# A change to a kernel

A Trainium2 kernel in raw Bass. Each change is traced through the code before it is run; then its result is given, and at the end why.

## The inputs

From the reference program:

~~~python
kernel_name = 'mk_early_fusion_d1_tok_img1024_r4_9fe0ab'
~~~

The reference program's inputs, by name, type and shape:

~~~text
x: float32 [64, 3, 224, 224]
txt: float32 [64, 32, 256]
L0_tok_W_embed: float32 [768, 256]
L0_tok_b_embed: float32 [256]
L0_tok_pos_embed: float32 [1, 196, 256]
L0_attn_Wq: float32 [256, 256]
L0_attn_Wk: float32 [256, 256]
L0_attn_Wv: float32 [256, 256]
L0_attn_Wo: float32 [256, 256]
L0_attn_bo: float32 [256]
L0_ffn_w_up: float32 [1024, 256]
L0_ffn_w_down: float32 [256, 1024]
~~~

## The kernel

This version passes the check below. Parts that the changes do not touch are left out, as marked.

~~~python
from contextlib import ExitStack
import numpy as np
import concourse.bass as bass
from concourse import mybir
ALU = mybir.AluOpType
ACT = mybir.ActivationFunctionType
AX = mybir.AxisListType
F32 = mybir.dt.float32
F32R = mybir.dt.float32r
F16 = mybir.dt.float16
BF16 = mybir.dt.bfloat16
B, C, SIDE, PATCH = 64, 3, 224, 16
NS = SIDE // PATCH
NPATCH = NS * NS
TXT = 32
S = NPATCH + TXT
R = S // 2
RP1 = NPATCH - R
D, H, HD, FF = 256, 16, 16, 1024
NPAIR = B // 2
T2 = 2 * S
TP = 2 * NPATCH
PROWS = 2 * C * NS
PCOLS = PATCH * SIDE
NFF = FF // 128
NXG = [(0, 5), (5, 10), (10, 14)]
VW = 2 * HD
Q4 = 4
SW = S + R
# ... lines 30 to 36 stand in the diff
PER = {"pix": 6, "emb": 2, "up": 8, "o": 2, "ht": 2, "xt": 2, "qk": 4, "v": 2, "ss": 1,
       "dn": 2, "x2t": 2, "mt": 2}
LAG = {"pix": 0, "emb": 0, "ht": 0, "xt": 0, "qk": 0, "v": 1, "o": 3, "x2t": 3, "up": 3,
       "ss": 3, "dn": 3}
MTLAG = (1, 2)
def lag(name, k):
    return MTLAG[k] if name == "mt" else LAG[name]
NDENSE = len(DENSE)
assert NDENSE % 3 == 0
def build(nc, x, txt, w_embed, b_embed, pos, wqkvo, bo, w_upT, w_downT, out):
    with ExitStack() as ctx:
# ... lines 48 to 55 left out
        posb = sb("posb", [R, 2, D], F32)
        borow = sb("borow", [R, D], F32)
        we = [sb("we_hi", [128, 6, D], F32R), sb("we_lo", [128, 6, D], F32R)]
        wa = [sb("wa_hi", [128, 4, 2, D], F32R), sb("wa_lo", [128, 4, 2, D], F32R)]
        wup = sb("wup", [128, 2, FF], BF16)
        wdn = sb("wdn", [128, NFF, D], BF16)
        tern = sb("tern", [128, 8], F32)
        pix = sb("pix", [PROWS, PCOLS], F32)
        pT = [sb("pT_hi", [128, 2, 2 * C * NPATCH], F32R), sb("pT_lo", [128, 2, 2 * C * NPATCH], F32R)]
        hT = sb("hT", [128, 2, TP], F32)
        h = sb("h", [128, 4, 4 * D], F32)
        st1 = sb("st1", [R, 4, 6], F32)
        mv1 = sb("mv1", [R, 4, 2], F32)
        rstd1 = sb("rstd1", [R, 4], F32)
        ve1 = sb("ve1", [R, 4], F32)
        exps = sb("exps", [R, 2, 4], F32)
        aT = [sb("aT_hi", [128, 2, T2], F32R), sb("aT_lo", [128, 2, T2], F32R)]
        ct = [sb("ct_hi", [128, 2, T2], F32R), sb("ct_lo", [128, 2, T2], F32R)]
# ... lines 74 to 86 left out
        rs = sb("rs", [128, 2, S], F32)
        cx = sb("cx", [128, 2, T2], F32)
        raw = sb("raw", [128, 2, 2, S], F32)
        xn = sb("xn", [R, 4 * D], F32)
        st2 = sb("st2", [R, 4, 6], F32)
        mv2 = sb("mv2", [R, 4, 2], F32)
        nb1 = sb("nb1", [R, 4], F32)
# ... lines 94 to 108 left out
        brow = xn[:, 0:D]
        dense = ctx.enter_context(nc.psum_tensor("dense", [128, 3, 512], F32))
        score = ctx.enter_context(nc.psum_tensor("score", [128, 4, 512], F32))
        pvps = ctx.enter_context(nc.psum_tensor("pvps", [128, 512], F32))
# ... lines 113 to 116 left out
        pe = {n: sem("pe_" + n) for n in ["pix", "emb", "ht", "xt", "qk", "v", "s", "st", "pv", "mt",
                                          "o", "x2t", "up", "ss", "dn", "init"]}
        a = {n: sem("a_" + n) for n in ["ro", "pix", "emb", "xt", "q", "v0", "exp", "mt", "raw",
                                        "ct", "x2t", "gelu", "sq", "w", "xn", "xn2"]}
        v = {n: sem("v_" + n) for n in ["pix", "h", "st1", "mv1", "nb", "ve1", "ve2", "rm2", "sc2", "rms", "cx", "xt", "km",
                                        "max", "m0", "mr", "m1", "m2", "rs", "ones", "ct", "h2", "st2",
                                        "mv2", "nb2", "x2t", "gl", "accl", "ss", "fin", "w"]}
        p = {n: sem("p_" + n) for n in ["mask", "gl", "bo", "rstd1", "pw2", "acc", "ss", "w"]}
        def began(pair):
            return not isinstance(pair, int) or pair >= 0
        def count(per, pair, k):
            return (min(pair, NPAIR - 1) if isinstance(pair, int) else pair) * per + k
        def apart(eng):
            eng.sem_inc(s_apart, 1)
        released = {"pix": v["pix"], "emb": a["emb"], "ht": v["h"], "xt": v["xt"],
                    "v": a["v0"], "o": v["h2"], "x2t": v["x2t"], "up": a["gelu"],
                    "ss": v["ss"], "dn": v["fin"], "mt": a["mt"]}
        def live(pair):
            return not isinstance(pair, int) or 0 <= pair < NPAIR
        def emptied(pair, name, k):
            m, back = DENSE.index((name, k)) - 3, 0
            while back < 3:
                if m < 0:
                    m, back = m + NDENSE, back + 1
                other, j = DENSE[m]
                if other != "spare":
                    before = pair + (lag(name, k) - back - lag(other, j))
                    if live(before):
                        if other == "qk":
                            return (v["km"] if j % 2 else a["q"]), count(2, before, j // 2 + 1)
                        return released[other], count(PER[other], before, j + 1)
                m -= 3
            return a["w"], 1
# ... lines 150 to 164 left out
        def bank_of(name, k):
            return dense[:, DENSE.index((name, k)) % 3]
        def hi_view(ap2d):
            return ap2d.bitcast(BF16)[:, 1::2]
        def col(blk, b):
            return b * S + blk * R
# ... lines 171 to 180 left out
        def _(sp):
            for i, (dst, src) in enumerate([
# ... lines 183 to 187 left out
                sp.dma_start(dst, src).then_inc(s_w, 16)
            xp = x.rearrange("b c (n q) w -> (b c n) (q w)", q=PATCH)
            def load_pixels(pair):
                sp.dma_start(pix[:], xp[bass.ds(pair * PROWS, PROWS), :]).then_inc(s_pix, 16)
            load_pixels(0)
            def store_result(pair, hs, blk):
                if live(pair):
                    sp.wait_ge(v["fin"], count(2, pair, blk + 1))
                    sp.dma_start(out[bass.ds(pair * 2, 2), blk * R:blk * R + R].rearrange("b r d -> r b d"),
                                 h[0:R, hs, 2 * D * blk:2 * D * blk + 2 * D].rearrange(
                                     "p (b d) -> p b d", b=2)).then_inc(s_out, 16)
            def repack(pair, k):
# ... lines 200 to 202 left out
                if k >= 2:
                    sp.wait_ge(v["cx"], count(4, pair, k - 1))
                    apart(sp)
                elif began(pair - 1):
                    sp.wait_ge(v["ct"], count(2, pair - 1, 2))
                    apart(sp)
                for y in range(2):
                    half = slice(64 * y, 64 * y + 64)
                    sp.dma_start(rs[half, k % 2], raw[1:128:2, k % 2, y]).then_inc(s_cx[k % 2], 16)
                    sp.dma_start(cx[half, c, b * S:b * S + S], raw[0:128:2, k % 2, y]).then_inc(s_cx[k % 2], 16)
            def step(t, hs):
# ... lines 214 to 216 left out
                if live(t):
# ... lines 218 to 220 left out
                    if began(t - 4):
                        sp.wait_ge(s_out, count(32, t - 4, 32))
                    sp.dma_start(h[RP1:R, hs, 2 * D:4 * D].rearrange("p (b d) -> p b d", b=2),
# ... lines 224 to 228 left out
                store_result(t - 3, (hs + 1) % 4, 0)
                store_result(t - 3, (hs + 1) % 4, 1)
# ... lines 231 to 235 left out
        def _(eng):
            def mm(*args, **kw):
                return nc.tensor.matmul(*args, **kw)
            def three(ps, stat, mov, start, stop):
                mm(ps, stat[0], mov[0], start=start, stop=False)
                mm(ps, stat[0], mov[1], start=False, stop=False)
                return mm(ps, stat[1], mov[0], start=False, stop=stop)
# ... lines 243 to 246 left out
            def pixels(pair, k):
                eng.wait_ge(*emptied(pair, "pix", k))
                ps = bank_of("pix", k)
# ... lines 250 to 252 left out
                for i, n in enumerate(range(n0, n1)):
                    last = nc.tensor.transpose(ps[:, i * PROWS:(i + 1) * PROWS],
                                               patches[:, ph, n], ident[0:PROWS, 0:PROWS])
                last.then_inc(pe["pix"], 1)
            def embed(pair, m, ph):
                if ph == 0:
                    eng.wait_ge(*emptied(pair, "emb", m))
                eng.wait_ge(v["pix"], count(6, pair, 3 * ph + 3))
                o = bank_of("emb", m)[:, 0:TP].rearrange("p (b n) -> p b n", b=2)
                for c in range(C):
                    mov = [q[:, ph].rearrange("p (b c n) -> p b c n", b=2, c=C)[:, :, c] for q in pT]
                    stat = [w[:, 2 * c + ph, m * 128:m * 128 + 128] for w in we]
                    last = three(o, stat, mov, ph == 0 and c == 0, ph == 1 and c == 2)
                if ph == 1:
                    last.then_inc(pe["emb"], 1)
            def hidden_rows(pair, blk):
                eng.wait_ge(*emptied(pair, "ht", blk))
                ps = bank_of("ht", blk)
# ... lines 271 to 273 left out
                for b in range(2):
                    for m in range(2):
                        c0 = b * NPATCH + blk * R
                        last = nc.tensor.transpose(ps[0:w, b * D + m * 128:b * D + m * 128 + 128],
                                                   hT[:, m, c0:c0 + w], ident[:])
                last.then_inc(pe["ht"], 1)
            def to_columns(pair, name, m, src):
                eng.wait_ge(*emptied(pair, name, m))
                ps = bank_of(name, m)
                for blk in range(2):
                    for b in range(2):
                        c0 = (2 * blk + b) * D + m * 128
                        last = nc.tensor.transpose(ps[:, col(blk, b):col(blk, b) + R], src[:, c0:c0 + 128],
                                                   ident[0:R, 0:R])
                last.then_inc(pe[name], 1)
            def queries_keys(pair, k):
                eng.wait_ge(*emptied(pair, "qk", k))
                ps = bank_of("qk", k)
                if k == 0:
                    eng.wait_ge(v["xt"], count(2, pair, 2))
                for c in range(2):
# ... lines 295 to 310 stand in the diff
                if m == 0:
                    eng.wait_ge(v["x2t"], count(2, pair, 2))
                for c in range(2):
                    for i in range(2):
                        last = mm(ps[:, 0:T2], wup[:, c, m * 128:m * 128 + 128], xT2[i][:, c],
                                  start=(c == 0 and i == 0), stop=(c == 1 and i == 1))
                last.then_inc(pe["up"], 1)
            def sum_squares(pair):
                eng.wait_ge(*emptied(pair, "ss", 0))
                ps = bank_of("ss", 0)
                eng.wait_ge(v["accl"], count(1, pair, 1))
                for j in range(4):
                    c0 = col(j // 2, j % 2)
                    mm(ps[0:R, j:j + 1], hi_view(acc[:, c0:c0 + R]), onesb[:, 0:1], start=True, stop=False)
                    last = mm(ps[0:R, j:j + 1], accl[:, c0:c0 + R], onesb[:, 0:1], start=False, stop=True)
                last.then_inc(pe["ss"], 1)
            def down(pair, blk, part):
                if part == 0:
                    eng.wait_ge(*emptied(pair, "dn", blk))
                    if blk == 0:
                        eng.wait_ge(v["gl"], count(5, pair, 5))
                        eng.wait_ge(p["gl"], count(3, pair, 3))
                b = part // 2
                c0 = col(blk, b)
                ps = bank_of("dn", blk)[0:R, b * D:b * D + D]
                for m in range(4 * (part % 2), 4 * (part % 2) + 4):
                    mm(ps, hi_view(g[:, m, c0:c0 + R]), wdn[:, m], start=(m == 0), stop=False)
                    last = mm(ps, gl[:, m, c0:c0 + R], wdn[:, m], start=False, stop=(m == NFF - 1))
                if part == 3:
                    last.then_inc(pe["dn"], 1)
            def quad(i):
                return slice(32 * i, 32 * i + 32)
            def scores_columns(t, u, k):
# ... lines 344 to 349 left out
                if r == 0:
                    eng.wait_ge(a["mt"], count(2, pair, b + 1))
# ... lines 352 to 355 left out
                for kb in range(2):
                    c0 = b * S + kb * R
                    for i in range(4):
                        last = mm(score[0:R, i, kb * S:S + kb * R], km[quad(i), buf, m, par, c0:c0 + R],
                                  qs[quad(i), buf, m, c0:b * S + S], start=False, stop=True,
                                  skip_group_check=True)
                last.then_inc(pe["st"], 1)
            def scores_rows(t, u, k):
# ... lines 364 to 369 left out
                for qb in range(2):
                    for i in range(4):
                        mm(score[0:R, i, qb * R:qb * S + R], qs[quad(i), 1 - u, m, b * S + qb * R:b * S + qb * R + R],
                           km[quad(i), 1 - u, m, par, b * S:b * S + R + qb * R], start=True, stop=False,
                           skip_group_check=True)
                for i in range(4):
                    o = score[0:R, i, 0:SW].rearrange("p (x w) -> p x w", w=R)[:, 0:3:2]
                    last = mm(o, identb[0:R, 0:R], cmask[0:R].rearrange("p (o w) -> p o w", o=1).broadcast_to([R, 2, R]),
                              start=False, stop=True, skip_group_check=True)
                last.then_inc(pe["s"], 1)
            def weighted_values(pair, par, gi):
# ... lines 381 to 386 left out
                elif gi == 0 and began(pair - 1):
# ... lines 388 to 390 left out
                for kb in range(2):
                    for i in range(4):
                        last = mm(pvps[quad(i), half * S + kb * R:half * S + S],
                                  vp[:, par, 2 * kb + b, 8 * (r // 2) + 2 * i + half],
                                  P_[:, i, kb * S:S + kb * R], start=(kb == 0), stop=(kb == 1),
                                  skip_group_check=True)
                last.then_inc(pe["pv"], 1)
            def maxima_rows(pair, b):
                eng.wait_ge(v["m2"], count(2, pair, b + 1))
                eng.wait_ge(*emptied(pair, "mt", b))
                for qb in range(2):
                    last = nc.tensor.transpose(bank_of("mt", b)[:, 0:256].bitcast(BF16)[:, qb * R:qb * R + R],
                                               mp[:, b, qb].rearrange("p i c -> p (i c)"), identb[0:R, 0:R])
                last.then_inc(pe["mt"], 1)
            def step(t, hs):
                u = hs % 2
                A, Bm, Cc, Dd = live(t), live(t - 1), live(t - 2), live(t - 3)
# ... lines 408 to 421 stand in the diff
                        pixels(t, 5)
                    if A and k == 2:
                        embed(t, 0, 1)
                    if Dd and k == 2:
                        eng.wait_ge(a["xn2"], count(4, t - 3, 4))
                        to_columns(t - 3, "x2t", 0, xn)
                        to_columns(t - 3, "x2t", 1, xn)
                    if Dd and k == 3:
                        for m in range(3, 8):
                            up(t - 3, m)
                    if A and k == 4:
# ... lines 433 to 439 stand in the diff
                    if Dd and k == 6:
# ... lines 441 to 455 stand in the diff
                    pair, gi = (t - 2, k + 2) if k < 6 else (t - 1, k - 6)
                    if live(pair):
                        weighted_values(pair, u if k < 6 else 1 - u, gi)
                    if A and k == 0:
# ... lines 460 to 465 stand in the diff
                        up(t - 3, 0)
                        up(t - 3, 1)
                        up(t - 3, 2)
                    if A and k == 3:
                        embed(t, 1, 0)
                        embed(t, 1, 1)
                    if Bm and k == 4:
                        maxima_rows(t - 1, 0)
                    if Dd and k == 4:
                        down(t - 3, 0, 0)
# ... lines 476 to 481 stand in the diff
            act = nc.scalar.activation
            gf = g[:].rearrange("p a b -> p (a b)")
            eng.wait_ge(s_w, 16 * 7)
            act(we[0][:].rearrange("p a b -> p (a b)"), gf[:, 0:1536], ACT.Copy).then_inc(a["w"], 1)
            act(wa[0][:].rearrange("p a b c -> p (a b c)"), gf[:, 1536:3584], ACT.Copy).then_inc(a["w"], 1)
            def reorder(pair, ph):
                if ph == 0:
                    eng.wait_ge(s_pix, count(16, pair, 16))
                    if began(pair - 4):
# ... lines 491 to 493 left out
                    if began(pair - 1):
                        eng.wait_ge(pe["pix"], count(6, pair - 1, 6))
                half = PCOLS // 2
                act(patches[:, ph].rearrange("p n (q w) -> p q n w", q=8),
                    pix[:, ph * half:ph * half + half].rearrange("p (q n w) -> p q n w", q=8, n=NS),
                    ACT.Copy).then_inc(a["ro"], 1)
            def pixels_hi(pair, k):
                n0, n1 = NXG[k % 3]
                eng.wait_ge(pe["pix"], count(6, pair, k + 1))
                if k == 0:
                    if began(pair - 1):
                        eng.wait_ge(pe["emb"], count(2, pair - 1, 2))
                src = bank_of("pix", k)[:, 0:(n1 - n0) * PROWS].rearrange("p (n r) -> p r n", r=PROWS)
                dst = pT[0][:, k // 3].rearrange("p (r n) -> p r n", n=NS)[:, :, n0:n1]
                act(dst, src, ACT.Copy).then_inc(a["pix"], 1)
            def hi_part(name, m, dst, pair):
                eng.wait_ge(pe[name], count(2, pair, m + 1))
                act(dst[:, m], bank_of(name, m)[:, 0:T2], ACT.Copy).then_inc(a[name], 1)
            def exponential(t, k):
# ... lines 513 to 517 left out
                elif began(pair - 1):
# ... lines 519 to 522 left out
            def gelu(pair, m):
                eng.wait_ge(pe["up"], count(8, pair, m + 1))
                if m == 0:
                    if began(pair - 1):
                        eng.wait_ge(pe["dn"], count(2, pair - 1, 2))
                act(g[:, m], bank_of("up", m)[:, 0:T2], ACT.Gelu).then_inc(a["gelu"], 1)
            def square(pair, m):
# ... lines 530 to 532 left out
                elif m == 0 and began(pair - 1):
                    eng.wait_ge(p["acc"], count(7, pair - 1, 7))
                act(sq[:, m % 4], g[:, m], ACT.Square).then_inc(a["sq"], 1)
            def queries(pair, u, m):
                eng.wait_ge(pe["qk"], count(4, pair, 2 * m + 1))
                if began(pair - 2):
                    eng.wait_ge(pe["st"], count(8, pair - 2, 8))
                act(qs[:, u, m], bank_of("qk", 2 * m)[:, 0:T2], ACT.Copy).then_inc(a["q"], 1)
            def value_rows(pair, u, blk):
                eng.wait_ge(pe["v"], count(2, pair, blk + 1))
                if blk == 0 and began(pair - 2):
                    eng.wait_ge(pe["pv"], count(8, pair - 2, 8))
                dst = vp[:, u, 2 * blk:2 * blk + 2].rearrange("p b e c -> p (b e) c")[:, :, 0:VW:2]
                act(dst, bank_of("v", blk)[0:R, 0:2 * D].rearrange("p (e c) -> p e c", c=HD),
                    ACT.Copy).then_inc(a["v0"], 1)
            def normalized(src, dst, scale, bias, s_out_, s_bias, pair):
                eng.wait_ge(s_bias, count(1, pair, 1))
                for j in range(4):
                    act(dst[:, j * D:j * D + D], src[:, j * D:j * D + D], ACT.Identity,
                        bias=bias[:, j:j + 1], scale=scale[:, j:j + 1]).then_inc(s_out_, 1)
            def maxima(pair, b):
                eng.wait_ge(pe["mt"], count(2, pair, b + 1))
                if began(pair - 1):
                    eng.wait_ge(pe["st"], count(8, pair - 1, 4 * b + 4))
# ... lines 557 to 562 stand in the diff
                    eng.wait_ge(s_cx[k % 2], count(128, pair, 64))
                elif began(pair - 1):
                    eng.wait_ge(s_cx[k % 2], count(128, pair - 1, 128))
                act(raw[:, k % 2].rearrange("p y s -> p (y s)"), pvps[:, 0:T2], ACT.Copy).then_inc(a["raw"], 1)
            def hidden_columns(pair, m):
                eng.wait_ge(pe["emb"], count(2, pair, m + 1))
                if m == 0 and began(pair - 1):
                    eng.wait_ge(pe["ht"], count(2, pair - 1, 2))
                act(hT[:, m], bank_of("emb", m)[:, 0:TP], ACT.Copy).then_inc(a["emb"], 1)
            reorder(0, 0)
            reorder(0, 1)
            def step(t, hs):
                u = hs % 2
# ... lines 576 to 583 stand in the diff
                        pixels_hi(t, 3)
                        pixels_hi(t, 4)
                        pixels_hi(t, 5)
                    if A and k == 2:
                        hidden_columns(t, 0)
                    if Dd and k == 2:
                        if began(t - 4):
                            eng.wait_ge(pe["up"], count(8, t - 4, 8))
                        hi_part("x2t", 0, xT2[0], t - 3)
                        hi_part("x2t", 1, xT2[0], t - 3)
                    if Dd and k == 3:
                        for m in range(8):
                            gelu(t - 3, m)
                            if 3 <= m < 7:
                                square(t - 3, m - 3)
                    if A and k == 4:
# ... lines 600 to 618 stand in the diff
                        pixels_hi(t, 2)
                    if Dd and k == 1:
                        if began(t - 4):
                            eng.wait_ge(pe["x2t"], count(2, t - 4, 2))
                        eng.wait_ge(pe["xt"], count(2, t - 1, 2))
                        normalized(h[0:R, (hs + 1) % 4], xn, sc2[:], nb2, a["xn2"], v["nb2"], t - 3)
                    if Dd and k == 3:
                        square(t - 3, 4)
# ... lines 627 to 632 stand in the diff
                    if A and k == 6:
                        if began(t - 1):
# ... lines 635 to 642 stand in the diff
                        unscaled(pair, gi // 2)
                    if following and k in (6, 7):
                        reorder(t + 1, k - 6)
            steps(step, eng)
        @block.vector
        def _(eng):
            tt, ts = nc.vector.tensor_tensor, nc.vector.tensor_scalar
# ... lines 650 to 671 left out
            ts(tern[:, 2:4], dense[:, 0, 0:2], 0.5 / (D * FF), None, ALU.mult).then_inc(v["w"], 1)
            ts(tern[:, 4:6], dense[:, 0, 0:2], -0.5 / (D * FF), None, ALU.mult).then_inc(v["w"], 1)
            eng.wait_ge(v["w"], 5)
            for i, (src, dst) in enumerate(((hf, wup[:].rearrange("p a b -> p (a b)")),
                                            (h2f, wdn[:].rearrange("p a b -> p (a b)")))):
                below = gf[:, 0:2048]
                if i == 0:
                    eng.wait_ge(a["w"], 2)
                    tt(we[1][:].rearrange("p a b -> p (a b)"), gf[:, 0:1536],
                       we[0][:].bitcast(F32).rearrange("p a b -> p (a b)"), ALU.subtract).then_inc(v["w"], 1)
                    tt(wa[1][:].rearrange("p a b c -> p (a b c)"), gf[:, 1536:3584],
                       wa[0][:].bitcast(F32).rearrange("p a b c -> p (a b c)"), ALU.subtract).then_inc(v["w"], 1)
# ... lines 684 to 686 left out
                ts(below, src, tern[:, 4 + i:5 + i], None, ALU.is_lt).then_inc(v["w"], 1)
# ... lines 688 to 691 left out
                nc.vector.scalar_tensor_tensor(out=dst, in0=src, scalar=tern[:, 2 + i:3 + i], in1=below,
                                               op0=ALU.is_gt, op1=ALU.subtract).then_inc(v["w"], 1)
            tt(posb[:], posb[:], brow.rearrange("p (o d) -> p o d", o=1).broadcast_to([R, 2, D]),
               ALU.add).then_inc(v["w"], 1)
            eng.wait_ge(v["w"], 12)
            def pixels_lo(pair, k):
                n0, n1 = NXG[k % 3]
                eng.wait_ge(a["pix"], count(6, pair, k + 1))
                src = bank_of("pix", k)[:, 0:(n1 - n0) * PROWS].rearrange("p (n r) -> p r n", r=PROWS)
                hi, lo = [q[:, k // 3].rearrange("p (r n) -> p r n", n=NS)[:, :, n0:n1] for q in
                          (pT[0][:].bitcast(F32), pT[1])]
                tt(lo, src, hi, ALU.subtract).then_inc(v["pix"], 1)
            def lo_part(name, m, hi, lo, pair):
                eng.wait_ge(a[name], count(2, pair, m + 1))
                tt(lo[:, m], bank_of(name, m)[:, 0:T2], hi[:, m], ALU.subtract).then_inc(v[name], 1)
            def collect(pair, k):
                b, c = divmod(k, 2)
                eng.wait_ge(s_cx[k % 2], count(128, pair, 64 * (k // 2) + 64))
                nc.vector.reciprocal(rs[:, k % 2], rs[:, k % 2]).then_inc(v["rs"], 1)
# ... lines 711 to 719 stand in the diff
                    if began(pair - 1):
                        eng.wait_ge(pe["dn"], count(2, pair - 1, 2))
                tt(gl[:, m], g[:, m], hi_view(g[:, m]), ALU.subtract).then_inc(v["gl"], 1)
            def residual(pair, hs, blk):
                eng.wait_ge(pe["o"], count(2, pair, blk + 1))
                if blk == 0:
                    eng.wait_ge(p["bo"], count(4, pair, 4))
                w = slice(2 * D * blk, 2 * D * blk + 2 * D)
                tt(h[0:R, hs, w], bank_of("o", blk)[0:R, 0:2 * D], h[0:R, hs, w], ALU.add).then_inc(v["h2"], 1)
            def moments(src, st, mv, s_st, s_mv, pair):
                for j in range(4):
                    eng.bn_stats(st[:, j], src[:, j * D:j * D + D]).then_inc(s_st, 1)
# ... lines 732 to 735 left out
            def maxima_unit(pair, k):
                b, r = divmod(k, 4)
                eng.wait_ge(pe["s"], count(8, pair, k + 1))
                if k % 4 == 0 and began(pair - 1):
# ... lines 740 to 743 left out
            def maxima_parts(pair, b):
                eng.wait_ge(v["max"], count(8, pair, 4 * b + 4))
                if began(pair - 1):
                    eng.wait_ge(pe["mt"], count(2, pair - 1, b + 1))
                part = [mp[:, b].rearrange("p q i c -> p (q i) c")[:, :, 4 * i:4 * i + 4] for i in range(3)]
                top, rest = [z[:, b].rearrange("p q i r -> p (q i) r") for z in (mx, mr)]
                ts(part[0], top, -1.0, None, ALU.mult).then_inc(v["m0"], 1)
                eng.wait_ge(v["m0"], count(2, pair, b + 1))
                nc.vector.scalar_tensor_tensor(out=rest, in0=top, scalar=-1.0, in1=part[0],
                                               op0=ALU.mult, op1=ALU.subtract).then_inc(v["mr"], 1)
                eng.wait_ge(v["mr"], count(2, pair, b + 1))
                nc.vector.tensor_copy(part[1], rest).then_inc(v["m1"], 1)
                eng.wait_ge(v["m1"], count(2, pair, b + 1))
                tt(part[2], rest, part[1], ALU.subtract).then_inc(v["m2"], 1)
            def hidden(pair, hs, blk):
                eng.wait_ge(pe["ht"], count(2, pair, blk + 1))
                if blk == 0:
                    if began(pair - 4):
                        eng.wait_ge(s_out, count(32, pair - 4, 32))
                w = R if blk == 0 else RP1
                tt(h[0:w, hs, 2 * D * blk:2 * D * blk + 2 * D].rearrange("p (b d) -> p b d", b=2),
                   bank_of("ht", blk)[0:w].rearrange("p (b d) -> p b d", b=2),
                   posb[0:w, blk].rearrange("p (o d) -> p o d", o=1).broadcast_to([w, 2, D]),
                   ALU.add).then_inc(v["h"], 1)
            def keys(pair, u, m):
                eng.wait_ge(pe["qk"], count(4, pair, 2 * m + 2))
                if began(pair - 2):
                    eng.wait_ge(pe["st"], count(8, pair - 2, 8))
                for par in range(2):
                    last = ts(km[:, u, m, par], bank_of("qk", 2 * m + 1)[:, 0:T2], pmask[:, par:par + 1], None,
                              ALU.mult)
                last.then_inc(v["km"], 1)
            def bias_of(mv, rstd, nb, s_nb):
                nc.vector.scalar_tensor_tensor(out=nb[:], in0=mv[:, :, 0:1].rearrange("p j o -> p (j o)"),
                                               scalar=-1.0, in1=rstd, op0=ALU.mult,
                                               op1=ALU.mult).then_inc(s_nb, 1)
            def scale_of(pair):
                eng.wait_ge(p["pw2"], count(1, pair, 1))
                tt(rm2[:, 0], pw2[:, 0], pw2[:, 1], ALU.mult).then_inc(v["rm2"], 1)
# ... lines 783 to 787 left out
                if began(pair - 1):
                    eng.wait_ge(a["xn2"], count(4, pair - 1, 4))
                tt(sc2[:], pw2[:, 0], rm2[:, 2], ALU.mult).then_inc(v["sc2"], 1)
# ... lines 791 to 798 left out
            def final(pair, hs, blk):
# ... lines 800 to 802 left out
                for b in range(2):
                    w = slice((2 * blk + b) * D, (2 * blk + b + 1) * D)
                    last = nc.vector.scalar_tensor_tensor(
                        out=h[0:R, hs, w], in0=bank_of("dn", blk)[0:R, b * D:b * D + D],
                        scalar=ssq[:, 2, 2 * blk + b:2 * blk + b + 1], in1=h[0:R, hs, w],
                        op0=ALU.mult, op1=ALU.add)
                last.then_inc(v["fin"], 1)
            def step(t, hs):
                u = hs % 2
                A, Bm, Cc, Dd = live(t), live(t - 1), live(t - 2), live(t - 3)
# ... lines 813 to 820 stand in the diff
                        eng.wait_ge(v["h2"], count(2, t - 3, 2))
                        if began(t - 4):
                            eng.wait_ge(v["nb2"], count(1, t - 4, 1))
                        moments(h[0:R, (hs + 1) % 4], st2, mv2, v["st2"], v["mv2"], t - 3)
                        eng.wait_ge(v["mv2"], count(4, t - 3, 4))
                        if began(t - 4):
                            eng.wait_ge(p["pw2"], count(1, t - 4, 1))
# ... lines 828 to 830 left out
                    if A and k == 0:
# ... lines 832 to 834 left out
                    if A and k == 1:
                        pixels_lo(t, 3)
                        pixels_lo(t, 4)
                        pixels_lo(t, 5)
                    if Dd and k == 1:
                        scale_of(t - 3)
                    if Cc and k == 1:
                        collect(t - 2, 0)
# ... lines 843 to 858 stand in the diff
                        if began(t - 1):
                            eng.wait_ge(v["nb"], count(1, t - 1, 1))
                        moments(h[0:R, hs], st1, mv1, v["st1"], v["mv1"], t)
                        eng.wait_ge(v["mv1"], count(4, t, 4))
                        if began(t - 1):
                            eng.wait_ge(p["rstd1"], count(1, t - 1, 1))
                        ts(ve1[:], mv1[:, :, 1:2].rearrange("p j o -> p (j o)"), EPS, None,
                           ALU.add).then_inc(v["ve1"], 1)
                    if A and k == 5:
                        eng.wait_ge(p["rstd1"], count(1, t, 1))
                        if began(t - 1):
                            eng.wait_ge(a["xn"], count(4, t - 1, 4))
                        bias_of(mv1, rstd1[:], nb1, v["nb"])
                    if Dd and k == 5:
                        eng.wait_ge(p["acc"], count(7, t - 3, 7))
                        if began(t - 4):
                            eng.wait_ge(pe["ss"], count(1, t - 4, 1))
                        tt(accl[:], acc[:], hi_view(acc[:]), ALU.subtract).then_inc(v["accl"], 1)
                    if Dd and k == 6:
                        eng.wait_ge(pe["ss"], count(1, t - 3, 1))
                        if began(t - 4):
                            eng.wait_ge(p["ss"], count(1, t - 4, 1))
                        ts(ssq[:, 0], bank_of("ss", 0)[0:R, 0:4], 1.0 / FF, None, ALU.mult).then_inc(v["ss"], 1)
                        final(t - 3, (hs + 1) % 4, 0)
                        final(t - 3, (hs + 1) % 4, 1)
# ... lines 884 to 900 stand in the diff
            tt, ts = nc.gpsimd.tensor_tensor, nc.gpsimd.tensor_scalar
            for idn in (ident, identb):
                eng.memset(idn[:], 0.0).then_inc(p["w"], 1)
            eng.memset(cmask[:], 0.0).then_inc(p["w"], 1)
            eng.wait_ge(p["w"], 3)
            for idn in (ident, identb):
                nc.gpsimd.affine_select(out=idn[:], in_=idn[:], compare_op=ALU.not_equal, fill=1.0, base=0,
# ... lines 908 to 911 left out
            def causal(pair, gi):
                eng.wait_ge(a["exp"], count(8, pair, gi + 1))
                apart(eng)
                for c0 in (0, S):
# ... lines 916 to 918 left out
            def gelu_lo(pair, m):
                eng.wait_ge(a["gelu"], count(8, pair, m + 1))
                if m == 0:
                    if began(pair - 1):
                        eng.wait_ge(pe["dn"], count(2, pair - 1, 2))
                tt(gl[:, m], g[:, m], hi_view(g[:, m]), ALU.subtract).then_inc(p["gl"], 1)
            def accumulate(pair, m):
                eng.wait_ge(a["sq"], count(8, pair, m + 1))
                if m == 1:
                    if began(pair - 1):
                        eng.wait_ge(pe["ss"], count(1, pair - 1, 1))
                    if began(pair - 1):
# ... lines 931 to 933 left out
                tt(acc[:], sq[:, 0] if m == 1 else acc[:], sq[:, m % 4], ALU.add).then_inc(p["acc"], 1)
            def step(t, hs):
                A, Dd = live(t), live(t - 3)
                for k in range(8):
                    if Dd and k == 1:
                        eng.wait_ge(v["ve2"], count(1, t - 3, 1))
                        if began(t - 4):
                            eng.wait_ge(v["sc2"], count(1, t - 4, 1))
                        tt(pw2[:], ve2[:], exps[:], ALU.pow).then_inc(p["pw2"], 1)
                    if Dd and k == 3:
                        gelu_lo(t - 3, 0)
                        gelu_lo(t - 3, 2)
                        gelu_lo(t - 3, 4)
                        accumulate(t - 3, 1)
                        accumulate(t - 3, 2)
                    if Dd and k == 4:
                        accumulate(t - 3, 4)
                        accumulate(t - 3, 5)
                    if Dd and k == 6:
                        eng.wait_ge(v["ss"], count(1, t - 3, 1))
                        if began(t - 4):
                            eng.wait_ge(v["rms"], count(2, t - 4, 2))
                        tt(ssq[:, 1], ssq[:, 0], exps[:, 1], ALU.pow).then_inc(p["ss"], 1)
# ... lines 957 to 959 left out
                    if Dd and k == 3:
                        accumulate(t - 3, 3)
                    if A and k == 4:
                        eng.wait_ge(v["ve1"], count(1, t, 1))
                        if began(t - 1):
                            eng.wait_ge(a["xn"], count(4, t - 1, 4))
                        tt(rstd1[:], ve1[:], exps[:, 0], ALU.pow).then_inc(p["rstd1"], 1)
                    if Dd and k == 4:
                        accumulate(t - 3, 6)
                        accumulate(t - 3, 7)
                    if A and k in (6, 7):
                        if k == 6:
                            eng.wait_ge(a["xn"], count(4, t, 4))
                        for j in (2 * k - 12, 2 * k - 11):
                            tt(h[0:R, hs, j * D:j * D + D], h[0:R, hs, j * D:j * D + D], borow[:],
                               ALU.add).then_inc(p["bo"], 1)
            steps(step, eng)
def kernel(x, txt, L0_tok_W_embed, L0_tok_b_embed, L0_tok_pos_embed, L0_attn_Wq, L0_attn_Wk,
# ... lines 978 to 982 left out
    we = np.asarray(L0_tok_W_embed).reshape(6, 128, D).transpose(1, 0, 2).reshape(128, 6 * D)
    wq, wk, wv, wo = (np.asarray(z).T for z in (L0_attn_Wq, L0_attn_Wk, L0_attn_Wv, L0_attn_Wo))
    wo = wo.reshape(2, 4, 2, HD, D).transpose(0, 2, 1, 3, 4).reshape(D, D)
    wqkvo = np.stack([wq, wk, wv, wo]).reshape(4, 2, 128, D)
    wqkvo = wqkvo.transpose(2, 0, 1, 3).reshape(128, 8 * D)
    w_upT = np.asarray(L0_ffn_w_up).T.reshape(2, 128, FF).transpose(1, 0, 2).reshape(128, 2 * FF)
    w_downT = np.asarray(L0_ffn_w_down).T.reshape(NFF, 128, D).transpose(1, 0, 2).reshape(128, NFF * D)
    pos = np.asarray(L0_tok_pos_embed)[0]
    pos = np.concatenate([pos, pos[:TXT]]).reshape(2, R, D).transpose(1, 0, 2)
    arrays = {
        "x": contiguous(np.asarray(x)), "txt": contiguous(np.asarray(txt)), "w_embed": contiguous(we),
        "b_embed": contiguous(np.broadcast_to(np.asarray(L0_tok_b_embed), (R, D))),
        "pos": contiguous(pos), "wqkvo": contiguous(wqkvo),
        "bo": contiguous(np.broadcast_to(np.asarray(L0_attn_bo), (R, D))),
# ... lines 997 to 1001 left out
    out = nc.dram_tensor("out", (B, S, D), F32, kind="ExternalOutput").ap()
# ... lines 1003 to 1005 left out
~~~

## The check

Each version is built for the chip and then run in the instruction-level simulator with its race detector on. The run must end, and the outputs must be finite and agree with the reference within bounds. A version can fail by a data race, a semaphore race, a deadlock, NaN or inf, wrong values, a read of memory that it has not written, or a refusal by the build. The simulator fills memory that was never written with NaN and refuses most reads of bytes that still belong to an earlier tile. The race detector takes semaphore waits and drains, with what follows from them, as order. Queue order serves between TensorE's matmuls and transposes, except in the row-tile case below; on another engine it does not order a compute instruction's write after an earlier compute instruction's read, whatever the distance. It also counts as data races, when nothing orders them, two engines on one PSUM bank and 32-partition quadrant, reads included; two matmuls from different row tiles of one tiling mode into one bank and quadrant; and two Pool instructions in which different Q7 cores both read or both write the same 16 partitions, the cores being counted from each operand's start partition. A wait on an engine's compute instruction covers its earlier compute instructions. Most reads of SBUF or PSUM bytes last written under another tensor's name are refused, padding included.

## Change 1, to the kernel above

~~~diff
--- before.py
+++ after.py
@@ -30,7 +30,7 @@
 EPS = 1e-5
 RMS_EPS = 1e-8
 NEG = -1e30
-DENSE = [("mt", 1), ("o", 0), ("o", 1), ("pix", 0), ("pix", 1), ("pix", 2), ("v", 0), ("pix", 3), ("pix", 4),
+DENSE = [("o", 0), ("o", 1), ("pix", 0), ("pix", 1), ("pix", 2), ("mt", 1), ("v", 0), ("pix", 3), ("pix", 4),
          ("pix", 5), ("emb", 0), ("x2t", 0), ("x2t", 1), ("up", 0), ("up", 1), ("up", 2), ("up", 3), ("up", 4),
          ("up", 5), ("up", 6), ("up", 7), ("emb", 1), ("ht", 0), ("ht", 1), ("v", 1), ("mt", 0), ("dn", 0),
          ("dn", 1), ("ss", 0), ("xt", 0), ("xt", 1), ("qk", 0), ("qk", 1), ("qk", 2), ("qk", 3), ("spare", 0)]
@@ -295,16 +295,26 @@
                     last = three(ps[:, 0:T2], [w[:, k % 2, c, (k // 2) * 128:(k // 2) * 128 + 128] for w in wa],
                                  [q[:, c] for q in aT], c == 0, c == 1)
                 last.then_inc(pe["qk"], 1)
-            def token_product(pair, name, blk, wi):
-                eng.wait_ge(*emptied(pair, name, blk))
-                ps = bank_of(name, blk)
-                src = aT if name == "v" else ct
+            def values(pair, blk):
+                eng.wait_ge(*emptied(pair, "v", blk))
                 for b in range(2):
                     for c in range(2):
-                        last = three(ps[0:R, b * D:b * D + D],
-                                     [q[:, c, col(blk, b):col(blk, b) + R] for q in src],
-                                     [w[:, wi, c] for w in wa], c == 0, c == 1)
-                last.then_inc(pe[name], 1)
+                        last = three(bank_of("v", blk)[0:R, b * D:b * D + D],
+                                     [q[:, c, col(blk, b):col(blk, b) + R] for q in aT],
+                                     [w[:, 2, c] for w in wa], c == 0, c == 1)
+                last.then_inc(pe["v"], 1)
+            def projection(pair):
+                for b in range(2):
+                    eng.wait_ge(v["ct"], count(2, pair, b + 1))
+                    for blk in range(2):
+                        if b == 0:
+                            eng.wait_ge(*emptied(pair, "o", blk))
+                        for c in range(2):
+                            last = three(bank_of("o", blk)[0:R, b * D:b * D + D],
+                                         [q[:, c, col(blk, b):col(blk, b) + R] for q in ct],
+                                         [w[:, 3, c] for w in wa], c == 0, c == 1)
+                        if b == 1:
+                            last.then_inc(pe["o"], 1)
             def up(pair, m):
                 eng.wait_ge(*emptied(pair, "up", m))
                 ps = bank_of("up", m)
@@ -408,14 +418,10 @@
                 for k in range(8):
                     if Bm:
                         scores_rows(t, u, k)
-                    if Cc and k == 0:
-                        maxima_rows(t - 2, 1)
                     if Dd and k == 0:
-                        eng.wait_ge(v["ct"], count(2, t - 3, 2))
-                        token_product(t - 3, "o", 0, 3)
-                        token_product(t - 3, "o", 1, 3)
+                        projection(t - 3)
                     if Bm and k == 1:
-                        token_product(t - 1, "v", 0, 2)
+                        values(t - 1, 0)
                     if A and k == 1:
                         pixels(t, 3)
                         pixels(t, 4)
@@ -433,7 +439,7 @@
                         hidden_rows(t, 0)
                         hidden_rows(t, 1)
                     if Bm and k == 4:
-                        token_product(t - 1, "v", 1, 2)
+                        values(t - 1, 1)
                     if Dd and k == 5:
                         down(t - 3, 0, 1)
                         down(t - 3, 0, 2)
@@ -441,15 +447,10 @@
                         sum_squares(t - 3)
                         down(t - 3, 1, 1)
                         down(t - 3, 1, 2)
-                        down(t - 3, 1, 3)
                     if A and k == 7:
                         queries_keys(t, 0)
                         queries_keys(t, 1)
                     scores_columns(t, u, k)
-                    if A and k == 6:
-                        eng.wait_ge(a["xn"], count(4, t, 4))
-                        to_columns(t, "xt", 0, xn)
-                        to_columns(t, "xt", 1, xn)
                     if A and k == 7:
                         queries_keys(t, 2)
                         queries_keys(t, 3)
@@ -460,6 +461,8 @@
                         pixels(t, 0)
                         pixels(t, 1)
                         pixels(t, 2)
+                    if Cc and k == 0:
+                        maxima_rows(t - 2, 1)
                     if A and k == 1:
                         embed(t, 0, 0)
                     if Dd and k == 2:
@@ -476,6 +479,12 @@
                     if Dd and k == 5:
                         down(t - 3, 0, 3)
                         down(t - 3, 1, 0)
+                    if Dd and k == 6:
+                        down(t - 3, 1, 3)
+                    if A and k == 6:
+                        eng.wait_ge(a["xn"], count(4, t, 4))
+                        to_columns(t, "xt", 0, xn)
+                        to_columns(t, "xt", 1, xn)
             steps(step, eng)
         @block.scalar
         def _(eng):
@@ -557,6 +566,12 @@
                 ps = bank_of("mt", b)[:, 0:256].bitcast(BF16)
                 act(mT[:, b, 0:S], ps[:, 0:S], ACT.Copy)
                 act(mT[:, b, S:SW], ps[:, R:S], ACT.Copy).then_inc(a["mt"], 1)
+            def context_hi(pair, b):
+                if b == 0 and began(pair - 1):
+                    eng.wait_ge(pe["o"], count(2, pair - 1, 2))
+                eng.wait_ge(v["cx"], count(4, pair, 2 * b + 2))
+                w = slice(b * S, b * S + S)
+                act(ct[0][:, :, w], cx[:, :, w], ACT.Copy).then_inc(a["ct"], 1)
             def unscaled(pair, k):
                 eng.wait_ge(pe["pv"], count(8, pair, 2 * k + 2))
                 if k >= 2:
@@ -576,8 +591,6 @@
                 A, Bm, Cc, Dd = live(t), live(t - 1), live(t - 2), live(t - 3)
                 following = A and (not isinstance(t, int) or t + 1 < NPAIR)
                 for k in range(8):
-                    if Cc and k == 0:
-                        maxima(t - 2, 1)
                     if Bm and k == 1:
                         value_rows(t - 1, 1 - u, 0)
                     if A and k == 1:
@@ -600,19 +613,11 @@
                         hidden_columns(t, 1)
                     if Bm and k == 4:
                         value_rows(t - 1, 1 - u, 1)
-                    if Cc and k == 7:
-                        if began(t - 3):
-                            eng.wait_ge(pe["o"], count(2, t - 3, 2))
-                        eng.wait_ge(v["cx"], count(4, t - 2, 4))
-                        for c in range(2):
-                            act(ct[0][:, c], cx[:, c], ACT.Copy).then_inc(a["ct"], 1)
-                    if A and k == 5:
-                        if began(t - 1):
-                            eng.wait_ge(pe["xt"], count(2, t - 1, 2))
-                        if began(t - 3):
-                            eng.wait_ge(pe["x2t"], count(2, t - 3, 2))
-                        normalized(h[0:R, hs], xn, rstd1[:], nb1, a["xn"], v["nb"], t)
+                    if A and k == 7:
+                        queries(t, u, 0)
                     exponential(t, k)
+                    if Cc and k == 0:
+                        maxima(t - 2, 1)
                     if A and k == 0:
                         pixels_hi(t, 0)
                         pixels_hi(t, 1)
@@ -627,6 +632,8 @@
                         square(t - 3, 5)
                     if Bm and k == 4:
                         maxima(t - 1, 0)
+                    if Cc and k == 4:
+                        context_hi(t - 2, 0)
                     if Dd and k == 4:
                         square(t - 3, 6)
                         square(t - 3, 7)
@@ -635,8 +642,15 @@
                             eng.wait_ge(pe["v"], count(2, t - 1, 2))
                         hi_part("xt", 0, aT[0], t)
                         hi_part("xt", 1, aT[0], t)
+                    if Cc and k == 7:
+                        context_hi(t - 2, 1)
+                    if A and k == 5:
+                        if began(t - 1):
+                            eng.wait_ge(pe["xt"], count(2, t - 1, 2))
+                        if began(t - 3):
+                            eng.wait_ge(pe["x2t"], count(2, t - 3, 2))
+                        normalized(h[0:R, hs], xn, rstd1[:], nb1, a["xn"], v["nb"], t)
                     if A and k == 7:
-                        queries(t, u, 0)
                         queries(t, u, 1)
                     pair, gi = (t - 2, k + 2) if k < 6 else (t - 1, k - 6)
                     if live(pair) and gi % 2 == 1:
@@ -711,9 +725,10 @@
                 eng.wait_ge(v["rs"], count(4, pair, k + 1))
                 w = slice(b * S, b * S + S)
                 tt(cx[:, c, w], cx[:, c, w], rs[:, k % 2], ALU.mult).then_inc(v["cx"], 1)
-            def context_lo(pair, c):
-                eng.wait_ge(a["ct"], count(2, pair, c + 1))
-                tt(ct[1][:, c], cx[:, c], ct[0][:, c].bitcast(F32), ALU.subtract).then_inc(v["ct"], 1)
+            def context_lo(pair, b):
+                eng.wait_ge(a["ct"], count(2, pair, b + 1))
+                w = slice(b * S, b * S + S)
+                tt(ct[1][:, :, w], cx[:, :, w], ct[0][:, :, w].bitcast(F32), ALU.subtract).then_inc(v["ct"], 1)
             def gelu_lo(pair, m):
                 eng.wait_ge(a["gelu"], count(8, pair, m + 1))
                 if m == 1:
@@ -813,8 +828,8 @@
                 for k in range(8):
                     if Bm:
                         maxima_unit(t - 1, k)
-                    if Bm and k in (3, 7):
-                        maxima_parts(t - 1, k // 4)
+                    if Bm and k == 3:
+                        maxima_parts(t - 1, 0)
                     if Dd and k == 0:
                         residual(t - 3, (hs + 1) % 4, 0)
                         residual(t - 3, (hs + 1) % 4, 1)
@@ -843,16 +858,12 @@
                     if Dd and k == 2:
                         lo_part("x2t", 0, xT2[0], xT2[1], t - 3)
                         lo_part("x2t", 1, xT2[0], xT2[1], t - 3)
-                    if Dd and k == 3:
-                        gelu_lo(t - 3, 1)
-                        gelu_lo(t - 3, 3)
-                    if Dd and k == 4:
-                        gelu_lo(t - 3, 5)
-                        gelu_lo(t - 3, 6)
-                        gelu_lo(t - 3, 7)
                     if A and k == 4:
                         hidden(t, hs, 0)
                         hidden(t, hs, 1)
+                    if Dd and k == 4:
+                        gelu_lo(t - 3, 6)
+                        gelu_lo(t - 3, 7)
                     if A and k == 4:
                         eng.wait_ge(v["h"], count(2, t, 2))
                         eng.wait_ge(s_txt, count(16, t, 16))
@@ -884,17 +895,23 @@
                     if A and k == 6:
                         lo_part("xt", 0, aT[0][:].bitcast(F32), aT[1], t)
                         lo_part("xt", 1, aT[0][:].bitcast(F32), aT[1], t)
+                    if Dd and k == 3:
+                        gelu_lo(t - 3, 1)
+                        gelu_lo(t - 3, 3)
+                        gelu_lo(t - 3, 5)
                     if Cc and k in (3, 5):
                         collect(t - 2, k // 2)
-                    if Cc and k == 6:
-                        collect(t - 2, 3)
+                    if Cc and k == 5:
+                        context_lo(t - 2, 0)
                     if A and k == 7:
                         keys(t, u, 0)
                     if Cc and k == 7:
-                        context_lo(t - 2, 0)
+                        collect(t - 2, 3)
                         context_lo(t - 2, 1)
                     if A and k == 7:
                         keys(t, u, 1)
+                    if Bm and k == 7:
+                        maxima_parts(t - 1, 1)
             steps(step, eng)
         @block.gpsimd
         def _(eng):
~~~

### Trace

1. Hunks in diff order.
- `DENSE`: `("mt", 1)` moves from index 0 to index 5; o0, o1, pix0, pix1, pix2 each drop by one. Banks are index % 3.
- PE functions: `token_product` becomes `values` (aT, wa[2], bank v) and `projection` (ct, wa[3], banks o0/o1, waits `v["ct"]` per batch b).
- PE step k=0: `maxima_rows(t - 2, 1)` leaves its place before the projection and goes after `pixels(t, 0..2)`. `down(t-3,1,3)` and the two xt transposes move behind `scores_columns` at k=6.
- Scalar: new `context_hi(pair, b)` writes ct[0] per b half at k=4 and k=7; `maxima(t-2,1)` moves behind `exponential(t, 0)`; `normalized` moves behind `exponential(t, 5)`; `queries(t,u,0)` moves ahead of `exponential(t, 7)`.
- Vector: `context_lo` goes per b half, at k=5 and k=7; `maxima_parts(t-1,1)` goes to the end of k=7; the `gelu_lo` calls are spread over k=3 and k=4; `collect(t-2,3)` moves to k=7.

2. Bank rotation against PE issue order. Indices: o0 0, o1 1, pix0 2, pix1 3, pix2 4, mt1 5, v0 6, pix3 to pix5 7 to 9, emb0 10, x2t 11 and 12, up 13 to 20, emb1 21, ht 22 and 23, v1 24, mt0 25, dn 26 and 27, ss 28, xt 29 and 30, qk 31 to 34, spare 35. Length 36, so `NDENSE % 3 == 0` holds. PE issues o0, o1, pix0 to pix2, mt1, v0, pix3 and so on, in that order. Banks from v0 on are unchanged; only the first six change.

3. What does each of the first six wait for? With pair t-3, o0 has m = -3, so index 33, qk2, back 1: before = t-3+3-1 = t-1, `a["q"]` count 2 of t-1, reached in the previous step. o1 goes to qk3, `v["km"]` of t-1. pix0 goes to the spare, then to qk1 of t-1. pix1 goes to index 0, o0 of t-3, `v["h2"]`; pix2 to o1 of t-3. These are all satisfied by earlier steps or by `residual`, which precedes the first pixel work on Vector at k=0.

4. mt1 at pair t-2: m = 5 - 3 = 2, `DENSE[2]` is `("pix", 0)`. `before = pair + (lag(name, k) - back - lag(other, j))` = t-2 + (2 - 0 - 0) = t, because `MTLAG = (1, 2)` and pix has lag 0. When t is live the result is `released["pix"]` = `v["pix"]` with count(6, t, 1). So `maxima_rows(t-2, 1)` waits until pix0 of the current step has been fully split on Vector. For t=2 the target is 13.

5. Who raises `v["pix"]` to 13? Only `pixels_lo`: `eng.wait_ge(a["pix"], count(6, pair, k + 1))` and then the subtract with `.then_inc(v["pix"], 1)`. For pair 2, k=0 it needs `a["pix"]` ≥ 13. `a["pix"]` is incremented only in `pixels_hi`, on the Scalar queue. Pairs 0 and 1 contribute six each, 12 in all, so the 13th must be `pixels_hi(2, 0)`.

6. Where does Scalar issue `pixels_hi(t, 0)`? At k=0 the new text reads `exponential(t, k)`, then `if Cc and k == 0: maxima(t - 2, 1)`, then `if A and k == 0: pixels_hi(t, 0)`. So `maxima(t-2, 1)` is ahead of it on the queue. `maxima` begins with `eng.wait_ge(pe["mt"], count(2, pair, b + 1))`; for pair 0, b=1 that is 2.

7. Who gives `pe["mt"]` its second increment? `maxima_rows(0, 0)` gave the first, in step t=1 at k=4. The second is `maxima_rows(0, 1)`, in step t=2 at k=0, after `pixels(2, 0..2)`. The next one, `maxima_rows(1, 0)` at k=4 of that step, is behind it on the in-order PE queue, so it cannot stand in.

8. Can anything break the ring? PE stands at `emptied`: `v["pix"]` ≥ 13. Vector cannot give it before `a["pix"]` ≥ 13. Scalar stands at `pe["mt"]` ≥ 2 ahead of the instruction that would raise `a["pix"]`. The Trainium skill on PSUM states that the ScalarE queue is strict FIFO, and a semaphore wait on its stream holds what follows. The three waits form a cycle: PE mt1 → Vector pix lo → Scalar pix hi → Scalar maxima → PE mt1. The left-out Vector lines at k=0 do not matter: wherever `pixels_lo(2,0)` stands, it needs `a["pix"]`.

9. Is the cycle avoided in the first trips? At t=0 and t=1, `Cc = live(t - 2)` is false, so neither `maxima_rows(t-2,1)` nor `maxima(t-2,1)` is issued. At t=2, A and Cc are both true, so the first trip that uses mt1 stops. With the former index 0, mt1 went to index 33, qk2 of t-1, which needed nothing from the current step; the moved table entry creates the dependency.

10. Remaining places: context halves. `context_hi(pair, 0)` waits `pe["o"]` of pair-1 before overwriting ct[0], and `v["cx"]` count 2, which covers `collect` 0 and 1 for b=0. `context_lo` waits `a["ct"]`, so its write of ct[1] follows the same `pe["o"]`. `projection` waits `v["ct"]` b+1, one increment per half, two per pair. The next pair's `repack` waits `v["ct"]` count 2 before rewriting cx; repack of b=1 touches columns S to 2S, disjoint from the b=0 half. These close.

11. PE at k=4, `down(t-3,0,0)`, needs `v["gl"]` 5: `gelu_lo` 1, 3, 5 at Vector k=3 and 6, 7 at k=4 after `hidden`, whose transposes precede it on PE. mt0 needs `v["h"]` of t, also ahead. xt0 and xt1 go to dn0 and dn1 of t-3; `down(1,3)` is issued before them on PE, so `fin` can come. `maxima_parts(t-1,1)` at the end of k=7 precedes its consumer in the next step. No fault appears in these.

12. Ranking: the cycle of step 8 is certain on every schedule and is met in step t=2, k=0, before any output of pair 0 is stored. No race or wrong operand was found earlier. The forecast is that the run stops with PE, Scalar and Vector each waiting on another.

Verdict before the run: it deadlocks (chance of passing: 3 in 100).

### Result

The version deadlocked.

~~~text
DeadlockException: Deadlock detected!
simulate(): machine quiescent with 54 timeline(s) still parked — deadlock:
  core 0 I-10704: parked on SemWait { wait: SyncWait { sync_type: semaphore, id: 124, ant_name: Some("a_pix"), wait_mode: sem_ge_imm, wait_value: Some(13), wait_reg: None }, receive_overhead_ns: 7 }
  core 0 I-1249: parked on SemWait { wait: SyncWait { sync_type: semaphore, id: 139, ant_name: Some("v_pix"), wait_mode: sem_ge_imm, wait_value: Some(13), wait_reg: None }, receive_overhead_ns: 29 }
[cut]
~~~

## Trying a fix

Steps 4 to 8 found this. The `a_pix` 13 wait is Vector's `pixels_lo(2, 0)`; the `v_pix` 13 wait is PE's `maxima_rows(0, 1)`. Scalar must issue `pixels_hi(t, 0)` before `maxima(t - 2, 1)`, matching PE's order; the moved table entry can then stay.

~~~diff
--- before.py
+++ after.py
@@ -617,10 +617,10 @@
                         queries(t, u, 0)
                     exponential(t, k)
-                    if Cc and k == 0:
-                        maxima(t - 2, 1)
                     if A and k == 0:
                         pixels_hi(t, 0)
                         pixels_hi(t, 1)
                         pixels_hi(t, 2)
+                    if Cc and k == 0:
+                        maxima(t - 2, 1)
                     if Dd and k == 1:
                         if began(t - 4):
~~~

With `pixels_hi(2, 0)` first, `a["pix"]` reaches 13, `pixels_lo` follows and mt1 gets its bank. No count changes, and `maxima(t - 2, 1)` still precedes `exponential(t, 1)`, whose scores likely need `a["mt"]`. The pixel copies wait only for PE work ahead of `maxima_rows` and for `residual`. The remaining risk is a fault in the other moves that the stop at t=2 hid; their printed waits appear to close. Chance of passing: 83 in 100.

The patched version passed the check.

The run confirms that the ring is gone and that no second fault lay behind it in the simulator; it was not run on a chip. The patch cures the fault, gives up no part of the change, and moves only `maxima(t - 2, 1)` behind three copies on the Scalar queue. The forecast's "wait only for PE work ahead of `maxima_rows` and for `residual`" is too narrow: `pixels_hi(t, 0)` also depends, through `emptied`, on `v["km"]` of pair t-1.

## Why change 1 failed

The rule comes from the code and the message: waits on in-order queues must not form a ring. A table entry that takes its bank from work of the current step has to be written and consumed behind that work on every queue that carries both. The printed part of the message shows the waits of PE and Vector; Scalar's wait on `pe["mt"]` is read from the code, and the patch, which changes only Scalar's order, bears it out.

The first kernel also issued `maxima(t - 2, 1)` before `pixels_hi`. It was protected by index 0, whose predecessor was qk 2 of pair t-1, with `maxima_rows(t - 2, 1)` ahead of `pixels(t, 0)` on PE.

A chip would hang too: the hang guide names unsatisfiable semaphore waits as a cause (not run).

The trace in hindsight. The verdict before the run was right, and steps 4 to 8 decided it. Step 1 is wrong about the xt transposes, which does not touch the ring: the two already stood behind `scores_columns` at k=6, and what they move behind is `weighted_values`. Step 10's disjoint columns rest partly on left-out lines of `repack`, and step 3's order of pixel work on Vector on left-out lines at k=0; step 8 says the latter does not matter for the ring. The doubts closed in steps 10 and 11, the `ct` halves and the `gelu_lo` and `down` order, are supported by the patched version, which keeps those lines and passed in the simulator, though no run tested them alone.

To carry over. When an entry moves in a rotating bank table, recompute whose release its first write now waits for, with the pair lag; then, if that release comes from the same step, check on every engine in that chain that the releasing work is queued ahead of the write of the moved entry and of whatever waits for that write.
